# A change to a kernel

A Trainium2 kernel in Tile. Each change is traced through the code before it is run; then its result is given, and at the end why.

## The inputs

From the reference program:

~~~python
kernel_name = 'mk_seq_preln_d1_jaxref_r8_61decb'
_drawn_inputs = setup_inputs
def setup_inputs(seed: int=0):
    np.random.seed(seed)
    _w = jnp.asarray
    def _L0_attn_setup():
        import jax, jax.numpy as jnp
        import numpy as np
        import math
        NH, NKV, D = (32, 8, 128)
        def _alibi_slopes(n):
            cp2 = 2 ** math.floor(math.log2(n))
            base = 2.0 ** (-8.0 / cp2)
            slopes = base ** np.arange(1, cp2 + 1, dtype=np.float32)
            if cp2 != n:
                extra_base = 2.0 ** (-4.0 / cp2)
                extra = extra_base ** np.arange(1, 1 + 2 * (n - cp2), 2, dtype=np.float32)
                slopes = np.concatenate([slopes, extra])
            return slopes.astype(np.float32)
        key = jax.random.key(seed)
        k1, k2, k3 = jax.random.split(key, 3)
        B, S, H = (4, 128, 512)
        qkv_out = NH * D + 2 * NKV * D
        return {'hidden_states': jax.random.normal(k1, (B, S, H), jnp.float32) * 0.02, 'w_qkv': jax.random.normal(k2, (H, qkv_out), jnp.float32) * 0.02, 'w_o': jax.random.normal(k3, (NH * D, H), jnp.float32) * 0.02}
    _L0_attn_in = _L0_attn_setup()
    def _L0_ffn_setup():
        import jax, jax.numpy as jnp
        import numpy as np
        IN_F = 512
        OUT_F = 512
        N_CLUSTERS = 64
        THRESHOLD = 0.01
        TEMPERATURE = 0.1
        BATCH, SEQ = (4, 256)
        key = jax.random.key(seed)
        k1, k2, k3, k4, k5 = jax.random.split(key, 5)
        s = 1.0 / np.sqrt(IN_F)
        return {'input': jax.random.normal(k1, (BATCH, SEQ, IN_F), dtype=jnp.float32), 'weight': jax.random.normal(k2, (OUT_F, IN_F), dtype=jnp.float32) * s, 'bias': jax.random.uniform(k3, (OUT_F,), dtype=jnp.float32, minval=-s, maxval=s), 'centroids': jax.random.normal(k4, (N_CLUSTERS, IN_F), dtype=jnp.float32) * s, 'assignments': jax.random.randint(k5, (OUT_F,), 0, N_CLUSTERS, dtype=jnp.int32)}
    _L0_ffn_in = _L0_ffn_setup()
    _d = {'L0_attn_hidden_states': _L0_attn_in['hidden_states'], 'L0_attn_w_qkv': _L0_attn_in['w_qkv'], 'L0_attn_w_o': _L0_attn_in['w_o'], 'L0_ffn_weight': _L0_ffn_in['weight'], 'L0_ffn_bias': _L0_ffn_in['bias'], 'L0_ffn_centroids': _L0_ffn_in['centroids'], 'L0_ffn_assignments': _L0_ffn_in['assignments']}
    _x0 = _d['L0_attn_hidden_states']
    _d['L0_attn_hidden_states'] = jax.random.normal(jax.random.fold_in(jax.random.key(seed), 1), (8, 256, 512), dtype=_x0.dtype)
    del _x0
    return _d
def setup_inputs(seed=0):
    import zlib
    import numpy as np
    out = dict(_drawn_inputs(seed))
    spreads = {}
    factors = {'L0_ffn_bias': 3.354}
    for name, (base, spread) in spreads.items():
        noise = np.random.default_rng([zlib.crc32(name.encode()), seed]).standard_normal(out[name].shape)
        drawn = base * np.exp(spread * noise) if base else spread * noise
        out[name] = jnp.asarray(drawn.astype(out[name].dtype))
    for name, factor in factors.items():
        out[name] = (out[name] * factor).astype(out[name].dtype)
    return out
~~~

## The kernel

This version passes the check below.

~~~python
import math
from contextlib import ExitStack
import numpy as np
import concourse.bass as bass
import concourse.bacc as bacc
import concourse.tile as tile
from concourse import mybir
from concourse.bass import ts
from concourse.bass_utils import run_bass_kernel_spmd
from concourse.masks import make_identity
from concourse._compat import with_exitstack
F32 = mybir.dt.float32
I32 = mybir.dt.int32
AF = mybir.ActivationFunctionType
ALU = mybir.AluOpType
AX = mybir.AxisListType
PSUM = bass.MemoryType.PSUM
B, S, H = 8, 256, 512
NH, NKV, D = 32, 8, 128
G = NH // NKV
NCL = 64
P = 128
NC_H = H // P
PT_TOK = 2 * S
NPAIR = B // 2
TPP = PT_TOK // P
NT = B * S // P
EPS = 1e-5
THRESHOLD = 0.01
TEMPERATURE = 0.1
MASKED = 3.0e38
X2_BUFS = 8
def alibi_slopes(n):
    base = 2.0 ** (-8.0 / n)
    return [float(s) for s in base ** np.arange(1, n + 1, dtype=np.float32)]
def sqrt_distances():
    k = np.arange(P)[:, None]
    q = np.arange(S)[None, :]
    d = np.where(q >= k, np.sqrt(np.maximum(q - k, 0).astype(np.float32)), np.float32(MASKED))
    return np.ascontiguousarray(d.astype(np.float32))
@with_exitstack
def block_kernel(
    ctx: ExitStack,
    tc: tile.TileContext,
    x: bass.AP,
    w_qkv: bass.AP,
    w_o: bass.AP,
    w_ffn_t: bass.AP,
    ffn_bias: bass.AP,
    centroids_t: bass.AP,
    assignments: bass.AP,
    dist: bass.AP,
    out: bass.AP,
):
    nc = tc.nc
    xf = x.flatten_outer_dims()
    of = out.flatten_outer_dims()
    slopes = alibi_slopes(NH)
    ctx.enter_context(tc.manual_schedule())
    const = ctx.enter_context(tc.tile_pool(name="const", bufs=1))
    wpool = ctx.enter_context(tc.tile_pool(name="w", bufs=1))
    work = ctx.enter_context(tc.tile_pool(name="work", bufs=1))
    small = ctx.enter_context(tc.tile_pool(name="small", bufs=4))
    dram = ctx.enter_context(tc.tile_pool(name="dram", bufs=4, space=bass.MemoryType.DRAM))
    p_acc = ctx.enter_context(tc.tile_pool(name="p_acc", bufs=3, space=PSUM))
    p_long = ctx.enter_context(tc.tile_pool(name="p_long", bufs=1, space=PSUM))
    p_sc = ctx.enter_context(tc.tile_pool(name="p_sc", bufs=2, space=PSUM))
    p_tp = ctx.enter_context(tc.tile_pool(name="p_tp", bufs=1, space=PSUM))
    x2_hbm = [dram.tile([PT_TOK, H], F32, tag=f"x2_hbm{p}", name=f"x2_hbm{p}", bufs=1) for p in range(NPAIR - 2)]
    y_hbm = [dram.tile([PT_TOK, H], F32, tag=f"y_hbm{p}", name=f"y_hbm{p}", bufs=1) for p in range(NPAIR - 2)]
    alibi_hbm = [dram.tile([P, G * S], F32, tag=f"al_hbm{kv}", name=f"al_hbm{kv}", bufs=1) for kv in range(NKV)]
    sub = ALU.subtract
    gp, ve = nc.gpsimd.tensor_tensor, nc.vector.tensor_tensor
    def a_side(raw, s1, s2, s4):
        return dict(A11=raw[0], A12=raw[1], A21=raw[2], A22=raw[3], S1=s1, S2=s2, S3=raw[2], S4=s4)
    def b_side(raw, t1, t2, t4):
        return dict(B11=raw[0], B12=raw[1], B21=raw[2], B22=raw[3], T1=t1, T2=t2, T3=raw[1], T4=t4)
    def a_sums(tt, a, which="S1 S2 S3 S4"):
        for s in which.split():
            if callable(a[s]):
                a[s] = a[s]()
            if s == "S1":
                tt(a["S1"], a["A21"], a["A22"], ALU.add)
            elif s == "S2":
                tt(a["S2"], a["S1"], a["A11"], sub)
            elif s == "S3":
                tt(a["S3"], a["A11"], a["A21"], sub)
            else:
                tt(a["S4"], a["A12"], a["S2"], sub)
    def b_sums(tt, b, which="T1 T2 T3 T4"):
        for s in which.split():
            if callable(b[s]):
                b[s] = b[s]()
            if s == "T1":
                tt(b["T1"], b["B12"], b["B11"], sub)
            elif s == "T2":
                tt(b["T2"], b["B22"], b["T1"], sub)
            elif s == "T3":
                tt(b["T3"], b["B22"], b["B12"], sub)
            else:
                tt(b["T4"], b["B21"], b["T2"], sub)
    FACTORS = {1: ("A11", "B11"), 2: ("A12", "B21"), 3: ("S4", "B22"), 4: ("A22", "T4"),
               5: ("S1", "T1"), 6: ("S2", "T2"), 7: ("S3", "T3")}
    def strassen(name, tag, a, b, pairs, c, n):
        ps = {}
        def product(i, bank, first):
            mms = pairs(a[FACTORS[i][0]], b[FACTORS[i][1]])
            for j, (cols, lhsT, rhs) in enumerate(mms):
                nc.tensor.matmul(bank[:, cols], lhsT=lhsT, rhs=rhs, start=first and j == 0,
                                 stop=j == len(mms) - 1, skip_group_check=True)
        def like(bank, x):
            return bank[:, :n] if len(x.shape) == 2 else bank[:, :n].rearrange("p (e t) -> p e t", e=x.shape[1])
        def step(i):
            if i in (1, 5):
                pool, t = (p_long, tag) if i == 1 else (p_acc, "acc")
                ps[i] = pool.tile([P, 512], F32, tag=t, name=f"ps_{name}{'ac'[i == 5]}")
            if i in (1, 6, 7, 4):
                product(i, ps[1], i == 1)
                x = c[{1: 0, 6: 1, 7: 3, 4: 2}[i]]
                nc.scalar.copy(x, like(ps[1], x))
            elif i == 2:
                bank = p_acc.tile([P, 512], F32, tag="acc", name=f"ps_{name}b")
                product(2, bank, True)
                nc.vector.tensor_add(c[0], c[0], like(bank, c[0]))
            elif i == 5:
                product(5, ps[5], True)
                nc.vector.tensor_add(c[3], c[3], like(ps[5], c[3]))
            else:
                product(3, ps[5], False)
                nc.vector.tensor_add(c[1], c[1], like(ps[5], c[1]))
        return step
    x2 = {}
    def load_x2(t):
        x2[t] = work.tile([P, H], F32, tag="x2", name=f"x2_{t}", bufs=X2_BUFS)
        nc.sync.dma_start(x2[t], xf[ts(t, P), :])
    xn_sb = {}
    wv, wk, wq, wo = {}, {}, {}, {}
    HH = H // 2
    def load_wv(p, half, behind=None):
        w = wpool.tile([P, NC_H, 512], F32, tag="wv", name="wv")
        if behind is not None:
            nc.gpsimd.tensor_copy(w[:, 0, :1], behind[:, 0, :1])
        nc.sync.dma_start(
            w, w_qkv[:, (NH + NKV) * D + half * 512 : (NH + NKV) * D + (half + 1) * 512]
            .rearrange("(c p) n -> p c n", p=P))
        wv[p, half] = [w[:, 2 * k : 2 * k + 2, ts(m, HH)] for m in range(2) for k in range(2)]
    def load_w_ffn():
        w = wpool.tile([P, NC_H, H + NCL], F32, tag="wv", name="w_ffn")
        nc.sync.dma_start(w[:, :, :H], w_ffn_t.rearrange("(c p) n -> p c n", p=P))
        nc.sync.dma_start(w[:, :, H:], centroids_t.rearrange("(c p) n -> p c n", p=P))
        return w
    def load_wk(p, j):
        w = wpool.tile([P, NC_H, 2 * D], F32, tag="wk", name="wk")
        nc.sync.dma_start(
            w, w_qkv[:, (NH + 2 * j) * D : (NH + 2 * j + 2) * D].rearrange("(c p) n -> p c n", p=P))
        wk[p, j] = [w[:, 2 * k : 2 * k + 2, ts(m, D)] for m in range(2) for k in range(2)]
    def sum_weights(tt, blocks, at, n, which="S1 S2 S3 S4"):
        s = wpool.tile([P, 3, 2, n], F32, tag="e_t", name="e_t")
        blocks[at] = a_side(blocks[at], *(s[:, j] for j in range(3)))
        a_sums(tt, blocks[at], which)
    def load_wq(g):
        kv = g % NKV
        w = wpool.tile([P, NC_H, G * D], F32, tag="wq", name="wq", bufs=2)
        nc.sync.dma_start(
            w, w_qkv[:, kv * G * D : (kv + 1) * G * D].rearrange("(c p) n -> p c n", p=P))
        v = w.rearrange("p (k c) (e m d) -> p k c e m d", k=2, e=2, m=2)
        s = [lambda n=n, b=b: wpool.tile([P, 2, 2, D], F32, tag=f"wq_{n}", name=f"wq_{n}", bufs=b)
             for n, b in (("s1", 2), ("s2", 1), ("s4", 1))]
        wq[g] = a_side([v[:, k, :, :, m, :] for m in range(2) for k in range(2)], *s)
    def load_wo(g):
        kv = g % NKV
        w = wpool.tile([P, 2, 2, 2, HH], F32, tag="wo", name="wo", bufs=2)
        nc.sync.dma_start(
            w.rearrange("p e k n c -> p (e k) (n c)"),
            w_o[kv * G * D : (kv + 1) * G * D, :].rearrange("(h p) n -> p h n", p=P))
        t = [lambda n=n, b=b: wpool.tile([P, 2, HH], F32, tag=f"wo_{n}", name=f"wo_{n}", bufs=b)
             for n, b in (("t1", 2), ("t2", 1), ("t4", 1))]
        wo[g] = b_side([w[:, :, k, n, :] for k in range(2) for n in range(2)], *t)
    for i in range(TPP):
        load_x2(i)
    load_wk(0, 0)
    load_wq(0)
    eps = const.tile([P, 1], F32, name="eps")
    nc.gpsimd.memset(eps, EPS)
    ones = const.tile([P, P], F32, name="ones")
    nc.gpsimd.memset(ones, 1.0)
    ident = const.tile([P, P], F32, name="ident")
    make_identity(nc, ident)
    dist_sb = const.tile([P, S], F32, name="dist_sb")
    nc.gpsimd.dma_start(dist_sb, dist)
    hits_any = const.tile([P, NCL], F32, name="hits_any")
    nc.vector.memset(hits_any, 0.0)
    bias_bc = const.tile([P, H], F32, name="bias_bc")
    def norm_stats(*tiles):
        n = len(tiles)
        mv = small.tile([P, 2, 2], F32, tag="mv", name="mv", bufs=2)[:, :n]
        for j, t in enumerate(tiles):
            stats = small.tile([P, 6], F32, tag="stats", name=f"stats_{t}")
            nc.vector.bn_stats(stats, x2[t])
            nc.vector.bn_aggr(mv[:, j], stats)
        return mv, tiles
    def norm_root(found):
        mv, tiles = found
        rstd = small.tile([P, 2], F32, tag="rstd", name="rstd", bufs=2)[:, : len(tiles)]
        nc.scalar.activation(rstd, mv[:, :, 1], AF.Sqrt, bias=eps)
        return mv, tiles, rstd
    def norm_scale(found):
        mv, tiles, rstd = found
        nc.vector.reciprocal(rstd, rstd)
        shift = small.tile([P, 2], F32, tag="shift", name="shift", bufs=2)[:, : len(tiles)]
        nc.vector.scalar_tensor_tensor(shift, mv[:, :, 0], -1.0, rstd, ALU.mult, ALU.mult)
        return tiles, rstd, shift
    def norm_write(found, tags=("xn", "xn")):
        tiles, rstd, shift = found
        for j, t in enumerate(tiles):
            xn = xn_sb[t] = work.tile([P, H], F32, tag=tags[j], name=f"xn_{t}", bufs=2)
            nc.scalar.activation(xn, x2[t], AF.Identity, bias=shift[:, j : j + 1], scale=rstd[:, j : j + 1])
    def normalise(found, tags=("xn", "xn")):
        norm_write(norm_scale(norm_root(found)), tags)
    def transpose_into(dst, xn, t, tp=None, copy=nc.scalar.copy):
        if tp is None:
            tp = p_tp.tile([P, 512], F32, tag="tp", name=f"tpx_{t}")
        for c in range(NC_H):
            nc.tensor.transpose(tp[:, ts(c, P)], xn[:, ts(c, P)], ident)
        copy(dst, tp.rearrange("p (c q) -> p c q", c=NC_H))
    xT = {}
    xB = {}
    def norm_tile(p, i, **kw):
        if i == 0:
            xT[p] = work.tile([P, NC_H, PT_TOK], F32, tag="xT", name="xT", bufs=2)
        t = p * TPP + i
        transpose_into(xT[p][:, :, ts(i, P)], xn_sb[t], t, **kw)
    def sum_x(p, which):
        if p in xB:
            b_sums(ve, xB[p], which)
            return
        s = work.tile([P, 3, 2, S], F32, tag="xT_t", name="xT_t")
        xB[p] = b_side([xT[p][:, 2 * k : 2 * k + 2, ts(n, S)] for k in range(2) for n in range(2)],
                       *(s[:, j] for j in range(3)))
        b_sums(ve, xB[p], which)
    kT_sb, qT_sb, v_sb = {}, {}, {}
    def project_v(p, half, i):
        if i == 0:
            v_sb[p, half] = work.tile([P, TPP, 512], F32, tag="v", name="v", bufs=2)
        v = v_sb[p, half]
        return strassen("v", "aw", wv[p, half], xB[p],
                        lambda w, x: [(slice(0, HH), x[:, c, ts(i, P)], w[:, c, :]) for c in range(2)],
                        [v[:, n * 2 + i, ts(m, HH)] for m in range(2) for n in range(2)], HH)
    def project_k(p, j):
        kT = kT_sb[p, j] = work.tile([P, 2, PT_TOK], F32, tag="kT", name="kT", bufs=2)
        return strassen("k", "aw", wk[p, j], xB[p],
                        lambda w, x: [(slice(0, S), w[:, c, :], x[:, c, :]) for c in range(2)],
                        [kT[:, m, ts(n, S)] for m in range(2) for n in range(2)], S)
    def project_q(g):
        qT = qT_sb[g] = work.tile([P, G, PT_TOK], F32, tag="qT", name="qT", bufs=2)
        v = qT.rearrange("p (e m) t -> p e m t", m=2)
        return strassen("q", "aq", wq[g], xB[g // NKV],
                        lambda w, x: [(ts(e, S), w[:, c, e, :], x[:, c, :]) for e in range(2) for c in range(2)],
                        [v[:, :, m, ts(n, S)] for m in range(2) for n in range(2)], 512)
    bias_sb = {}
    def alibi_bias(g):
        p, kv = divmod(g, NKV)
        t = bias_sb[g] = work.tile([P, G, S], F32, tag="alibi", name="alibi", bufs=2)
        if p == 0:
            for h in range(G):
                nc.gpsimd.tensor_scalar(t[:, h, :], dist_sb, -slopes[kv * G + h], None, ALU.mult)
            nc.sync.dma_start(alibi_hbm[kv], t.rearrange("p h q -> p (h q)"))
        else:
            nc.sync.dma_start(t.rearrange("p h q -> p (h q)"), alibi_hbm[kv])
    K0, K1 = G * S, G * P
    J0, J1 = K0 // 32, K1 // 32
    s_sb, inv_sb, bc_sb = {}, {}, {}
    def scores(u, i):
        g, bb = divmod(u, 2)
        qT, kT = qT_sb[g], kT_sb[g // NKV, g % NKV // 2][:, g % 2, :]
        t0 = bb * S
        bias = bias_sb[g]
        if i == 0:
            s_sb[u] = work.tile([P, K0 + K1], F32, tag="s", name="s", bufs=3)
        s = s_sb[u]
        sc = p_sc.tile([P, 512], F32, tag="sc", name="sc")
        if i < 2:
            hh = 2 * i
            nc.tensor.matmul(sc, lhsT=kT[:, t0 : t0 + P], rhs=qT[:, hh : hh + 2, t0 : t0 + S],
                             start=True, stop=True)
            nc.vector.scalar_tensor_tensor(
                s[:, hh * S : (hh + 2) * S], sc, D ** -0.5,
                bias[:, hh : hh + 2, :].rearrange("p h q -> p (h q)"), ALU.mult, ALU.add)
        else:
            nc.tensor.matmul(sc, lhsT=kT[:, t0 + P : t0 + S], rhs=qT[:, :, t0 + P : t0 + S],
                             start=True, stop=True)
            nc.vector.scalar_tensor_tensor(
                s[:, K0:].rearrange("p (h q) -> p h q", h=G), sc.rearrange("p (h q) -> p h q", h=G),
                D ** -0.5, bias[:, :, :P], ALU.mult, ALU.add)
    def over_keys(s, r, which, op):
        a, b = which * J0, 2 * J0 + which * J1
        first, second = r[:, a : a + J0], r[:, b : b + J1]
        nc.vector.tensor_reduce(first, s[:, :K0].rearrange("p (j q) -> p j q", q=32), AX.X, op, apply_transpose=True)
        nc.vector.tensor_reduce(second, s[:, K0:].rearrange("p (j q) -> p j q", q=32), AX.X, op, apply_transpose=True)
        late = first.rearrange("p (h i) -> p h i", h=G)[:, :, 4:8]
        nc.vector.tensor_tensor(late, late, second.rearrange("p (h i) -> p h i", h=G), op)
    def over_quadrants(u, r, has_max, has_sum):
        lo, hi = (0 if has_max else J0), (2 * J0 if has_sum else J0)
        tp = p_tp.tile([P, 512], F32, tag="tp", name="tp_r")
        nc.tensor.transpose(tp[:hi, :P], r[:, :hi], ident)
        row = small.tile([2 * J0, 32], F32, tag="row", name="row", bufs=2)
        for on, a, op in ((has_max, 0, ALU.max), (has_sum, J0, ALU.add)):
            if on:
                nc.vector.tensor_reduce(row[a : a + J0], tp[a : a + J0, :P].rearrange("j (c q) -> j q c", q=32),
                                        AX.X, op)
        if has_sum:
            nc.vector.reciprocal(row[J0:], row[J0:])
        hbm = dram.tile([2 * J0, 32], F32, tag="row_hbm", name="row_hbm")
        nc.sync.dma_start(hbm[lo:hi], row[lo:hi])
        for on, i in ((has_max, 0), (has_sum, 1)):
            if on:
                if i == 0 or u == 0:
                    bc_sb[u] = work.tile([P, 2, G, S], F32, tag="bc", name="bc")
                to = bc_sb[min(u, NU - 1)][:, i if u < NU else 0]
                if i == 1:
                    inv_sb[u - 1] = to
                nc.sync.dma_start(to.rearrange("p h q -> p (h q)"),
                                  hbm[ts(i, J0)].rearrange("j q -> (j q)").partition_broadcast(P))
    def subtract_max(u, i):
        s, mx = s_sb[u], bc_sb[u][:, 0]
        if i == 0:
            k0 = s[:, :K0].rearrange("p (h q) -> p h q", h=G)
            gp(k0, k0, mx, sub)
        else:
            k1 = s[:, K0:].rearrange("p (h q) -> p h q", h=G)
            ve(k1, k1, mx[:, :, P:], sub)
    o_sb = {}
    def attend(u, e):
        g, bb = divmod(u, 2)
        p, kv = divmod(g, NKV)
        v = v_sb[p, kv // 4]
        vc = ts(kv % 4, D)
        i0 = bb * 2
        pT, inv = s_sb[u], inv_sb[u]
        if e == 0:
            oT = work.tile([P, 2, 2, 2, P], F32, tag="oT", name="oT")
            o_s = work.tile([P, 3, 2, P], F32, tag="o_s", name="o_s")
            o_sb[u] = oT, a_side([oT[:, :, k, m, :] for m in range(2) for k in range(2)],
                                 *(o_s[:, j] for j in range(3)))
        oT = o_sb[u][0]
        hh = 2 * e
        av = p_acc.tile([P, 512], F32, tag="acc", name="av")
        av3 = av.rearrange("p (h q) -> p h q", h=2)
        nc.tensor.matmul(av, lhsT=v[:, i0, vc], rhs=pT[:, hh * S : (hh + 2) * S], start=True, stop=False)
        nc.tensor.matmul(av3[:, :, P:S], lhsT=v[:, i0 + 1, vc],
                         rhs=pT[:, K0 + hh * P : K0 + (hh + 2) * P].rearrange("p (h q) -> p h q", h=2),
                         start=False, stop=True)
        ve(oT[:, e].rearrange("p k m q -> p k (m q)"), av3, inv[:, hh : hh + 2, :], ALU.mult)
    late_adds = []
    def project_out(u):
        direct = u == NU - 1
        g, bb = divmod(u, 2)
        a, b = o_sb[u][1], wo[g]
        t = g // NKV * TPP + bb * 2
        c11, c12, c21, c22 = (x2[t + m][:, ts(n, HH)] for m in range(2) for n in range(2))
        snap = None if direct else work.tile([P, 3, HH], F32, tag="snap", name="snap")
        ps = {}
        def product(i, bank, first):
            x, y = a[FACTORS[i][0]], b[FACTORS[i][1]]
            for e in range(2):
                nc.tensor.matmul(bank[:, :HH], lhsT=x[:, e, :], rhs=y[:, e, :], start=first and e == 0,
                                 stop=e == 1, skip_group_check=True)
        def step(i):
            if i in (1, 6, 7, 4):
                if i == 1:
                    ps[1] = p_long.tile([P, 512], F32, tag="aw", name="ps_oa")
                product(i, ps[1], i == 1)
                if i == 4:
                    nc.vector.tensor_add(c21, c21, ps[1][:, :HH])
                else:
                    j, c = {1: (0, c11), 6: (1, c12), 7: (2, c22)}[i]
                    if direct:
                        nc.vector.tensor_add(c, c, ps[1][:, :HH])
                        return
                    nc.scalar.copy(snap[:, j], ps[1][:, :HH])
                    late_adds.append((c, snap[:, j]))
            elif i == 2:
                bank = p_acc.tile([P, 512], F32, tag="acc", name="ps_ob")
                product(2, bank, True)
                nc.vector.tensor_add(c11, c11, bank[:, :HH])
            else:
                if i == 5:
                    ps[5] = p_acc.tile([P, 512], F32, tag="acc", name="ps_oc")
                product(i, ps[5], i == 5)
                c = c22 if i == 5 else c12
                nc.vector.tensor_add(c, c, ps[5][:, :HH])
        return step
    def flush_adds():
        for c, s in late_adds:
            gp(c, c, s, ALU.add)
        late_adds.clear()
    y_sb, xnT_sb, stores = {}, {}, []
    def ffn_transpose(t, tag="xnT", **kw):
        xnT_sb[t] = work.tile([P, NC_H, P], F32, tag=tag, name=f"xnT_{tag}")
        transpose_into(xnT_sb[t], xn_sb[t], t, **kw)
    ffn_sb = {}
    SPLIT = (1, 2, 3)
    def ffn_product(t, w, at, n, bank, chunks=range(NC_H)):
        for c in chunks:
            nc.tensor.matmul(bank[:, :n], lhsT=xnT_sb[t][:, c, :], rhs=w[:, c, at : at + n],
                             start=c == 0, stop=c == NC_H - 1)
    def ffn_logits_product(t, w_ffn, pool=p_sc, tag="sc"):
        lg = pool.tile([P, 512], F32, tag=tag, name="lg")
        ffn_product(t, w_ffn, H, NCL, lg)
        ffn_sb[t] = lg[:, :NCL]
    def ffn_dense(t, w_ffn, chunks=range(NC_H), pool=p_acc, tag="acc"):
        if 0 in chunks:
            y_sb[t] = [pool.tile([P, 512], F32, tag=tag, name="ps_f")]
        ffn_product(t, w_ffn, 0, H, y_sb[t][0], chunks)
    def ffn_second(t, w_ffn):
        second = p_sc.tile([P, 512], F32, tag="sc", name="ps_lg")
        ffn_product(t, w_ffn, HH, HH + NCL, second)
        ffn_sb[t] = second[:, HH : HH + NCL]
        y_sb[t] = [None, second[:, :HH]]
    def ffn_first(t, w_ffn):
        first = p_acc.tile([P, 512], F32, tag="acc", name="ps_f")
        ffn_product(t, w_ffn, 0, HH, first)
        y_sb[t][0] = first[:, :HH]
    def ffn_max(t):
        lg = ffn_sb[t]
        nmax = small.tile([P, 1], F32, tag="cmax", name="cmax")
        nc.vector.tensor_reduce(nmax, lg, AX.X, ALU.max, negate=True)
        nc.vector.tensor_scalar(nmax, nmax, 1.0 / TEMPERATURE, None, ALU.mult)
        ffn_sb[t] = lg, nmax
    def ffn_exp(t, e=None):
        lg, nmax = ffn_sb[t]
        if e is None:
            e = small.tile([P, NCL], F32, tag="e", name="e", bufs=3)
        esum = small.tile([P, 1], F32, tag="esum", name="esum")
        nc.scalar.activation(e, lg, AF.Exp, bias=nmax, scale=1.0 / TEMPERATURE, accum_out=esum)
        ffn_sb[t] = e, esum
    def ffn_bias_add(t, y=None):
        if y is None:
            y = work.tile([P, H], F32, tag="y", name="y", bufs=2)
        n = H // len(y_sb[t])
        for h, ps in enumerate(y_sb[t]):
            nc.vector.tensor_add(y[:, ts(h, n)], ps, bias_bc[:, ts(h, n)])
        y_sb[t] = y
    def ffn_hits(t):
        e, esum = ffn_sb[t]
        nc.vector.reciprocal(esum, esum)
        nc.vector.tensor_scalar(e, e, esum, THRESHOLD, ALU.mult, ALU.is_gt)
        nc.vector.tensor_tensor(hits_any, hits_any, e, ALU.max)
    def ffn_qsel(t):
        qsel = small.tile([P, 1], F32, tag="qsel", name="qsel")
        nc.vector.tensor_reduce(qsel, ffn_sb[t][0], AX.X, ALU.max)
        ffn_sb[t] = qsel
    def ffn_end(t):
        p, i = divmod(t, TPP)
        y, qsel = y_sb[t], ffn_sb[t]
        if t in SPLIT:
            nc.vector.tensor_scalar(y, y, qsel, None, ALU.mult)
        else:
            nc.vector.scalar_tensor_tensor(y, y, qsel, x2[t], ALU.mult, ALU.add)
        if p < NPAIR - 2:
            stores.append((y_hbm[p][ts(i, P), :], y))
            stores.append((x2_hbm[p][ts(i, P), :], x2[t]))
    NG = NPAIR * NKV
    NU = 2 * NG
    SPP = 2 * NKV
    onehot = const.tile([NCL, H], F32, name="onehot")
    def load_assignments():
        asg = work.tile([NCL, H], I32, tag="y", name="asg", bufs=2)
        nc.sync.dma_start(asg, assignments.partition_broadcast(NCL))
        return asg
    def onehot_of_columns(asg):
        wrap = work.tile([NCL, H], F32, tag="y", name="wrap", bufs=2)
        nc.vector.tensor_copy(onehot, asg)
        nc.vector.tensor_scalar(wrap, onehot, 0.0, float(NCL), ALU.is_lt, ALU.mult)
        nc.vector.tensor_add(onehot, onehot, wrap)
        nc.vector.tensor_scalar(onehot, onehot, 0.0, float(NCL - 1), ALU.max, ALU.min)
        cid_i = const.tile([NCL, 1], I32, name="cid_i")
        nc.gpsimd.iota(cid_i, pattern=[[0, 1]], base=0, channel_multiplier=1)
        cid = const.tile([NCL, 1], F32, name="cid")
        nc.vector.tensor_copy(cid, cid_i)
        nc.vector.tensor_scalar(onehot, onehot, cid, None, ALU.is_equal)
    warm = small.tile([P, 1], F32, tag="qsel", name="warm")
    nc.scalar.activation(warm, eps, AF.Sqrt)
    tp1 = p_sc.tile([P, 512], F32, tag="sc", name="tpx_1")
    tp2 = p_sc.tile([P, 512], F32, tag="sc", name="tpx_2")
    for i in range(14):
        nc.tensor.matmul(tp1[:, :P], lhsT=ones, rhs=ones, start=True, stop=True)
    found01 = norm_stats(0, 1)
    normalise(found01)
    found23 = norm_stats(2, 3)
    norm_tile(0, 0)
    sum_x(0, "")
    found23 = norm_root(found23)
    norm_tile(0, 1, tp=tp1, copy=nc.vector.tensor_copy)
    norm_write(norm_scale(found23), tags=("y", "y"))
    alibi_bias(0)
    sum_weights(gp, wk, (0, 0), D, "S1")
    load_wv(0, 0, wk[0, 0]["S1"])
    a_sums(gp, wk[0, 0], "S2 S3 S4")
    a_sums(gp, wq[0], "S1 S2")
    load_wq(1)
    load_wo(0)
    nc.sync.dma_start(bias_bc, ffn_bias.partition_broadcast(P))
    k, q = project_k(0, 0), project_q(0)
    k(1)
    norm_tile(0, 2, tp=tp2, copy=nc.vector.tensor_copy)
    norm_tile(0, 3)
    k(2)
    sum_x(0, "T1 T2 T3 T4")
    a_sums(gp, wq[0], "S3 S4")
    q(1), q(2), k(6), k(7), k(5), k(4), k(3)
    sum_weights(ve, wv, (0, 0), HH)
    q(6), q(7), q(5), q(4), q(3)
    a_sums(gp, wq[1], "S1 S2 S3")
    w_ffn = None
    y_late = None
    back = []
    last = NT - TPP
    first_late = last - TPP
    found = None
    for u in range(NU + 2):
        g, bb = divmod(u, 2)
        p, kv = divmod(g, NKV)
        slot = u % SPP
        own, old, out_ = u < NU, 0 < u <= NU, u >= 2
        more_q, more_p = own and g + 1 < NG, own and p + 1 < NPAIR
        r = small.tile([P, 2 * (J0 + J1)], F32, tag="r", name="r", bufs=2) if own or old else None
        nothing = lambda i: None
        if own:
            scores(u, 0)
            scores(u, 1)
        flush_adds()
        if bb == 0 and g >= 1:
            b_sums(gp, wo[g - 1], "T2 T4")
        if 0 < u < NU:
            subtract_max(u - 1, 0)
        e, qq = nothing, nothing
        if own and slot in (0, 1, 8, 9):
            e = project_v(p, slot // 8, bb)
        elif own and slot in (3, 7, 11):
            e = project_k(p, (slot + 1) // 4)
        elif more_p and slot == 15:
            e = project_k(p + 1, 0)
        if more_q:
            if bb == 0:
                q = project_q(g + 1)
            qq = q
        ww = {}
        def w(*steps):
            for i in steps:
                if out_:
                    if i == 1:
                        ww[0] = project_out(u - 2)
                    ww[0](i)
        t_ffn = None
        if own and 3 <= slot < 7 and 0 < p < NPAIR - 1:
            t_ffn = (p - 1) * TPP + slot - 3
        if u >= NU - 2:
            t_ffn = first_late + u - (NU - 2)
        def f(part):
            if t_ffn is not None:
                if part == 0:
                    ffn_transpose(t_ffn)
                elif part == 1:
                    ffn_second(t_ffn, w_ffn)
                elif part == 1.5:
                    ffn_first(t_ffn, w_ffn)
                    ffn_max(t_ffn)
                    ffn_exp(t_ffn)
                elif part == 2:
                    ffn_bias_add(t_ffn, y_late[:, t_ffn % TPP, :] if t_ffn >= first_late else None)
                else:
                    ffn_hits(t_ffn)
                    ffn_qsel(t_ffn)
                    ffn_end(t_ffn)
        t_norm = None
        if more_p and slot in (10, 11):
            t_norm = (p + 1) * TPP + 2 * (slot - 10)
        elif own and p > 0 and slot in (2, 4) and p < NPAIR - 1:
            t_norm = (p - 1) * TPP + slot - 2
        elif u in (NU - 3, NU - 1):
            t_norm = (NPAIR - 2) * TPP + u - (NU - 3)
            if u == NU - 3:
                found_late = norm_stats(t_norm + 2, t_norm + 3)
        def norm(part):
            nonlocal found
            if t_norm is not None:
                found = (lambda _: norm_stats(t_norm, t_norm + 1), norm_root, norm_scale, norm_write)[part](found)
        def max_and_old():
            scores(u, 2)
            over_keys(s_sb[u], r, 0, ALU.max)
            if old:
                subtract_max(u - 1, 1)
            if u > 0 and slot in (0, 8):
                a_sums(ve, wv[p, slot // 8], "S3 S4")
        def more_sums():
            if more_p and slot == 14:
                sum_x(p + 1, "T3 T4")
        def exp_old():
            if old:
                nc.scalar.activation(s_sb[u - 1], s_sb[u - 1], AF.Exp)
        def sum_old():
            if old:
                over_keys(s_sb[u - 1], r, 1, ALU.add)
        alone = u == 0 or NU - 2 <= u < NU
        def rows_max():
            if alone:
                over_quadrants(u, r, True, False)
        def rows():
            if old:
                over_quadrants(u, r, own and not alone, True)
        def behind_rows():
            f(3)
            norm(2)
            if own and (slot == 7 or slot == 15 and more_p):
                sum_weights(ve, wv, (p, 1) if slot == 7 else (p + 1, 0), HH, "S1 S2")
            if more_p and slot == 13:
                sum_x(p + 1, "T1 T2")
        def av(i):
            if out_:
                attend(u - 2, i)
                if i == 1:
                    a_sums(gp, o_sb[u - 2][1])
        def x(i):
            if more_p and slot in (11, 12):
                norm_tile(p + 1, 2 * (slot - 11) + i)
        if bb == 0 and own:
            qq(1), e(1), max_and_old(), e(2), f(0), av(0), e(6), exp_old(), av(1), more_sums(), f(1), rows_max(), f(1.5), e(7), qq(2)
            if u == 4:
                onehot_of_columns(asg)
            f(2), norm(0), e(5), e(4), qq(6), e(3), x(0), w(1), x(1), sum_old(), w(5, 6), norm(1), qq(7), w(2)
            rows(), behind_rows(), w(7, 3), norm(3), w(4)
        elif u < NU - 1:
            e(1), qq(4), e(2), max_and_old(), f(0), e(6), av(0), exp_old(), e(7), av(1), f(1), f(1.5), e(5), qq(5)
            f(2), norm(0), e(4), e(3), x(0), w(1), x(1), sum_old(), w(5, 6), norm(1), qq(3), w(2)
            rows(), behind_rows()
            if u == NU - 3:
                found_late = norm_scale(norm_root(found_late))
            w(7, 3), norm(3), w(4)
        elif own:
            max_and_old(), f(0), av(0), exp_old(), av(1), rows_max(), f(1), f(1.5)
            f(2), w(1), sum_old(), w(5, 6), w(2)
            rows(), subtract_max(u, 0), subtract_max(u, 1)
            w(7)
            norm_write(found_late)
            nc.scalar.activation(s_sb[u], s_sb[u], AF.Exp)
            w(3), w(4)
            t_old = t_ffn
        elif bb == 0:
            sum_old(), av(0), av(1), f(0), f(1), rows()
            ffn_hits(t_old), ffn_qsel(t_old), ffn_end(t_old)
            f(1.5), w(1, 5), f(2), w(6, 2, 7)
            flush_adds()
            w(3, 4), f(3)
            found = norm_root(norm_stats(last, last + 1))
        else:
            av(0), f(0), norm_write(norm_scale(found), tags=("y", "y")), av(1), f(1)
            ffn_max(t_ffn), ffn_exp(t_ffn)
            w(1, 2, 5, 6, 3)
            found = norm_root(norm_stats(last + 2))
            w(7)
            ffn_transpose(last, "bc"), ffn_transpose(last + 1, "snap")
            norm_write(norm_scale(found))
            w(4)
            normalise(norm_stats(last + 3))
            ffn_first(t_ffn, w_ffn), f(2), f(3)
        for dst, src in stores:
            nc.sync.dma_start(dst, src)
        stores.clear()
        if bb == 0:
            if own and g + 2 < NG:
                load_wq(g + 2)
            if more_q:
                alibi_bias(g + 1)
                a_sums(gp, wq[g + 1], "S4")
            if slot in (2, 6, 10) and own or more_p and slot == 14:
                sum_weights(gp, wk, (p + (slot == 14), (slot + 2) // 4 % 4), D)
        else:
            if own and g + 2 < NG:
                a_sums(gp, wq[g + 2], "S1 S2 S3")
            if own:
                b_sums(gp, wo[g], "T1 T3")
            if more_q:
                load_wo(g + 1)
        if own and slot in (0, 4, 8):
            load_wk(p, slot // 4 + 1)
        if more_p and slot == 12:
            load_wk(p + 1, 0)
        if own and slot == 1 and 0 < p < NPAIR - 1 or u == NU - 6:
            w_ffn = load_w_ffn()
        if own and slot == (6 if 0 < p < NPAIR - 1 else 4):
            load_wv(p, 1)
        if more_p and slot == 10:
            load_wv(p + 1, 0)
        if more_p and slot == 8:
            for i in range(TPP):
                load_x2((p + 1) * TPP + i)
        if u == 2:
            asg = load_assignments()
        if u == NU - 3:
            y_late = work.tile([P, TPP, H], F32, tag="v", name="y_late", bufs=2)
        if u == NU:
            for i, (tag, pool) in enumerate((("xT", work), ("wq", wpool))):
                both = []
                for hbm in (x2_hbm[i], y_hbm[i]):
                    t = pool.tile([P, TPP, H], F32, tag=tag, name=f"back_{tag}", bufs=2)
                    nc.sync.dma_start(t, hbm.rearrange("(i p) h -> p i h", p=P))
                    both.append(t)
                back.append(both)
            y_last = [work.tile([P, 2, H], F32, tag=tag, name=f"y_{tag}", bufs=2) for tag in ("kT", "alibi")]
    y_of = lambda i: y_last[i // 2][:, i % 2, :]
    ffn_logits_product(last, w_ffn, p_long, "aq")
    ffn_transpose(last + 2, copy=nc.vector.tensor_copy)
    ffn_logits_product(last + 1, w_ffn)
    ffn_max(last), ffn_exp(last)
    ffn_transpose(last + 3, "o_s", tp=p_acc.tile([P, 512], F32, tag="acc", name="tpx_late"), copy=nc.vector.tensor_copy)
    ffn_max(last + 1), ffn_exp(last + 1)
    ffn_logits_product(last + 2, w_ffn), ffn_logits_product(last + 3, w_ffn)
    ffn_max(last + 2), ffn_exp(last + 2)
    ffn_hits(last)
    ffn_max(last + 3), ffn_exp(last + 3, work.tile([P, NCL], F32, tag="kT", name="e_last", bufs=2))
    ffn_dense(last, w_ffn, (0, 1))
    for i in (1, 2, 3):
        ffn_hits(last + i)
    cnt = p_tp.tile([P, 512], F32, tag="tp", name="cnt")
    nc.tensor.matmul(cnt[:NCL, :P], lhsT=hits_any, rhs=ones, start=True, stop=True)
    csel = work.tile([NCL, P], F32, tag="oT", name="csel")
    nc.vector.tensor_scalar(csel, cnt[:NCL, :P], 0.0, None, ALU.is_gt)
    ffn_dense(last + 1, w_ffn, (0,))
    rsel = p_tp.tile([P, 512], F32, tag="tp", name="rsel")
    nc.tensor.matmul(rsel, lhsT=csel, rhs=onehot, start=True, stop=True)
    ffn_dense(last, w_ffn, (2, 3))
    for i in (2, 3, 0):
        ffn_qsel(last + i)
    for i in (2, 3):
        nc.scalar.activation(y_of(i), bias_bc, AF.Copy, scale=ffn_sb[last + i])
        gp(y_of(i), y_of(i), x2[last + i], ALU.add)
    ffn_qsel(last + 1)
    ffn_dense(last + 1, w_ffn, (1, 2, 3))
    rsel_sb = work.tile([P, H], F32, tag="s", name="rsel_sb", bufs=3)
    nc.scalar.copy(rsel_sb, rsel)
    ffn_dense(last + 2, w_ffn, pool=p_long, tag="aw")
    ffn_dense(last + 3, w_ffn)
    for t in SPLIT:
        xt, yt = back[0][0][:, t, :], back[0][1][:, t, :]
        gp(yt, yt, rsel_sb, ALU.mult)
        gp(xt, xt, yt, ALU.add)
        nc.gpsimd.dma_start(of[ts(t, P), :], xt)
    xt, yt = back[1]
    nc.vector.copy_predicated(xt, rsel.bitcast(I32).unsqueeze(1).to_broadcast([P, TPP, H]), yt)
    nc.scalar.dma_start(of[PT_TOK : 2 * PT_TOK, :].rearrange("(i p) h -> p i h", p=P), xt)
    for n, t in enumerate((8, 9, 10, last, 11, last + 1, 0, last + 2, last + 3)):
        p, i = divmod(t, TPP)
        if t in (last, last + 1):
            ffn_bias_add(t, y_of(i)), ffn_end(t)
        if t >= last + 2:
            nc.vector.scalar_tensor_tensor(y_of(i), y_sb[t][0], ffn_sb[t], y_of(i), ALU.mult, ALU.add)
        if p < NPAIR - 2:
            xt, yt = back[p][0][:, i, :], back[p][1][:, i, :]
        else:
            xt, yt = x2[t], y_of(i) if t >= last else y_sb[t]
        nc.vector.copy_predicated(xt, rsel.bitcast(I32), yt)
        (nc.sync if n % 2 == 0 else nc.scalar).dma_start(of[ts(t, P), :], xt)
def kernel(**inputs):
    arrays = {
        "x": np.ascontiguousarray(inputs["L0_attn_hidden_states"]),
        "w_qkv": np.ascontiguousarray(inputs["L0_attn_w_qkv"]),
        "w_o": np.ascontiguousarray(inputs["L0_attn_w_o"]),
        "w_ffn_t": np.ascontiguousarray(np.asarray(inputs["L0_ffn_weight"]).T),
        "ffn_bias": np.ascontiguousarray(inputs["L0_ffn_bias"]),
        "centroids_t": np.ascontiguousarray(np.asarray(inputs["L0_ffn_centroids"]).T),
        "assignments": np.ascontiguousarray(inputs["L0_ffn_assignments"]),
        "dist": sqrt_distances(),
    }
    nc = bacc.Bacc("TRN2", target_bir_lowering=False, num_devices=1)
    args = [
        nc.dram_tensor(f"in_{name}", a.shape, mybir.dt.from_np(a.dtype), kind="ExternalInput").ap()
        for name, a in arrays.items()
    ]
    args.append(nc.dram_tensor("out_0", (B, S, H), F32, kind="ExternalOutput").ap())
    with tile.TileContext(nc) as tc:
        block_kernel(tc, *args)
    r = run_bass_kernel_spmd(nc, [{f"in_{name}": a for name, a in arrays.items()}], core_ids=[0])
    return r.results[0]["out_0"]
~~~

## The check

Each version is built for the chip and then run in the instruction-level simulator with its race detector on. The run must end, and the outputs must be finite and agree with the reference within bounds. A version can fail by a data race, a semaphore race, a deadlock, NaN or inf, wrong values, a read of memory that it has not written, or a refusal by the build. The simulator fills memory that was never written with NaN and refuses most reads of bytes that still belong to an earlier tile. Tile gives a tile its slot at its first write; tiles of one tag take their slots in the order in which the code first writes them, while other ready work may be reordered; a deadlock over slots is found when the kernel is built.

## Change 1, to the kernel above

~~~diff
--- before.py
+++ after.py
@@ -111,9 +111,12 @@
         def like(bank, x):
             return bank[:, :n] if len(x.shape) == 2 else bank[:, :n].rearrange("p (e t) -> p e t", e=x.shape[1])
         def step(i):
-            if i in (1, 5):
+            if i in (1, "5p") or i == 5 and 5 not in ps:
+                at = 1 if i == 1 else 5
                 pool, t = (p_long, tag) if i == 1 else (p_acc, "acc")
-                ps[i] = pool.tile([P, 512], F32, tag=t, name=f"ps_{name}{'ac'[i == 5]}")
+                ps[at] = pool.tile([P, 512], F32, tag=t, name=f"ps_{name}{'ac'[at == 5]}")
+                if at == 5:
+                    product(5, ps[5], True)
             if i in (1, 6, 7, 4):
                 product(i, ps[1], i == 1)
                 x = c[{1: 0, 6: 1, 7: 3, 4: 2}[i]]
@@ -123,9 +126,8 @@
                 product(2, bank, True)
                 nc.vector.tensor_add(c[0], c[0], like(bank, c[0]))
             elif i == 5:
-                product(5, ps[5], True)
                 nc.vector.tensor_add(c[3], c[3], like(ps[5], c[3]))
-            else:
+            elif i == 3:
                 product(3, ps[5], False)
                 nc.vector.tensor_add(c[1], c[1], like(ps[5], c[1]))
         return step
@@ -210,10 +212,13 @@
         shift = small.tile([P, 2], F32, tag="shift", name="shift", bufs=2)[:, : len(tiles)]
         nc.vector.scalar_tensor_tensor(shift, mv[:, :, 0], -1.0, rstd, ALU.mult, ALU.mult)
         return tiles, rstd, shift
-    def norm_write(found, tags=("xn", "xn")):
+    def norm_write(found, tags=("xn", "xn"), by_vector=False):
         tiles, rstd, shift = found
         for j, t in enumerate(tiles):
             xn = xn_sb[t] = work.tile([P, H], F32, tag=tags[j], name=f"xn_{t}", bufs=2)
+            if by_vector:
+                nc.vector.tensor_scalar(xn, x2[t], rstd[:, j : j + 1], shift[:, j : j + 1], ALU.mult, ALU.add)
+                continue
             nc.scalar.activation(xn, x2[t], AF.Identity, bias=shift[:, j : j + 1], scale=rstd[:, j : j + 1])
     def normalise(found, tags=("xn", "xn")):
         norm_write(norm_scale(norm_root(found)), tags)
@@ -485,14 +490,15 @@
     tp2 = p_sc.tile([P, 512], F32, tag="sc", name="tpx_2")
     for i in range(14):
         nc.tensor.matmul(tp1[:, :P], lhsT=ones, rhs=ones, start=True, stop=True)
-    found01 = norm_stats(0, 1)
-    normalise(found01)
+    found0 = norm_root(norm_stats(0))
+    found1 = norm_root(norm_stats(1))
+    norm_write(norm_scale(found0))
+    norm_write(norm_scale(found1), by_vector=True)
     found23 = norm_stats(2, 3)
     norm_tile(0, 0)
     sum_x(0, "")
-    found23 = norm_root(found23)
-    norm_tile(0, 1, tp=tp1, copy=nc.vector.tensor_copy)
-    norm_write(norm_scale(found23), tags=("y", "y"))
+    norm_tile(0, 1, tp=tp1)
+    norm_write(norm_scale(norm_root(found23)), tags=("y", "y"))
     alibi_bias(0)
     sum_weights(gp, wk, (0, 0), D, "S1")
     load_wv(0, 0, wk[0, 0]["S1"])
@@ -502,15 +508,15 @@
     load_wo(0)
     nc.sync.dma_start(bias_bc, ffn_bias.partition_broadcast(P))
     k, q = project_k(0, 0), project_q(0)
-    k(1)
+    k(1), k(2)
     norm_tile(0, 2, tp=tp2, copy=nc.vector.tensor_copy)
     norm_tile(0, 3)
-    k(2)
-    sum_x(0, "T1 T2 T3 T4")
+    sum_x(0, "T1 T2")
     a_sums(gp, wq[0], "S3 S4")
-    q(1), q(2), k(6), k(7), k(5), k(4), k(3)
-    sum_weights(ve, wv, (0, 0), HH)
-    q(6), q(7), q(5), q(4), q(3)
+    q(1), q(2)
+    sum_x(0, "T3 T4")
+    k("5p"), q(6), k(6), q(7), k(7), k(5), q(4), k(4)
+    q_first = q
     a_sums(gp, wq[1], "S1 S2 S3")
     w_ffn = None
     y_late = None
@@ -532,10 +538,10 @@
         flush_adds()
         if bb == 0 and g >= 1:
             b_sums(gp, wo[g - 1], "T2 T4")
-        if 0 < u < NU:
+        if 1 < u < NU:
             subtract_max(u - 1, 0)
         e, qq = nothing, nothing
-        if own and slot in (0, 1, 8, 9):
+        if own and u > 0 and slot in (0, 1, 8, 9):
             e = project_v(p, slot // 8, bb)
         elif own and slot in (3, 7, 11):
             e = project_k(p, (slot + 1) // 4)
@@ -589,7 +595,7 @@
         def max_and_old():
             scores(u, 2)
             over_keys(s_sb[u], r, 0, ALU.max)
-            if old:
+            if u > 1:
                 subtract_max(u - 1, 1)
             if u > 0 and slot in (0, 8):
                 a_sums(ve, wv[p, slot // 8], "S3 S4")
@@ -597,7 +603,7 @@
             if more_p and slot == 14:
                 sum_x(p + 1, "T3 T4")
         def exp_old():
-            if old:
+            if u > 1:
                 nc.scalar.activation(s_sb[u - 1], s_sb[u - 1], AF.Exp)
         def sum_old():
             if old:
@@ -624,7 +630,16 @@
         def x(i):
             if more_p and slot in (11, 12):
                 norm_tile(p + 1, 2 * (slot - 11) + i)
-        if bb == 0 and own:
+        if u == 0:
+            k(3), max_and_old()
+            sum_weights(ve, wv, (0, 0), HH, "")
+            e = project_v(0, 0, 0)
+            q_first("5p"), e(1), e(2), q_first(5), q_first(3), rows_max()
+            a_sums(ve, wv[0, 0])
+            qq(1), e(6), qq(2), e(7), e(5), qq(6), e(4), e(3), qq(7)
+            subtract_max(0, 0), subtract_max(0, 1)
+            nc.scalar.activation(s_sb[0], s_sb[0], AF.Exp)
+        elif bb == 0 and own:
             qq(1), e(1), max_and_old(), e(2), f(0), av(0), e(6), exp_old(), av(1), more_sums(), f(1), rows_max(), f(1.5), e(7), qq(2)
             if u == 4:
                 onehot_of_columns(asg)
@@ -647,23 +662,32 @@
             w(3), w(4)
             t_old = t_ffn
         elif bb == 0:
-            sum_old(), av(0), av(1), f(0), f(1), rows()
+            sum_old(), av(0), f(0), av(1), f(1), rows()
+            ffn_first(t_ffn, w_ffn), w(1, 5)
+            ffn_max(t_ffn), ffn_exp(t_ffn)
+            f(2), w(6)
+            flush_adds()
             ffn_hits(t_old), ffn_qsel(t_old), ffn_end(t_old)
-            f(1.5), w(1, 5), f(2), w(6, 2, 7)
+            w(2, 7)
             flush_adds()
-            w(3, 4), f(3)
-            found = norm_root(norm_stats(last, last + 1))
+            w(3, 4)
+            found = norm_stats(last, last + 1)
+            t_old = t_ffn
         else:
-            av(0), f(0), norm_write(norm_scale(found), tags=("y", "y")), av(1), f(1)
+            av(0), f(0)
+            found = norm_scale(norm_root(found))
+            av(1), norm_write(found, tags=("y", "y")), f(1)
+            ffn_hits(t_old), ffn_qsel(t_old), ffn_end(t_old)
             ffn_max(t_ffn), ffn_exp(t_ffn)
             w(1, 2, 5, 6, 3)
             found = norm_root(norm_stats(last + 2))
             w(7)
-            ffn_transpose(last, "bc"), ffn_transpose(last + 1, "snap")
+            ffn_transpose(last, "bc")
+            ffn_transpose(last + 1, "snap", tp=p_long.tile([P, 512], F32, tag="aq", name="tpx_late"))
             norm_write(norm_scale(found))
             w(4)
             normalise(norm_stats(last + 3))
-            ffn_first(t_ffn, w_ffn), f(2), f(3)
+            ffn_first(t_ffn, w_ffn)
         for dst, src in stores:
             nc.sync.dma_start(dst, src)
         stores.clear()
@@ -709,58 +733,69 @@
                 back.append(both)
             y_last = [work.tile([P, 2, H], F32, tag=tag, name=f"y_{tag}", bufs=2) for tag in ("kT", "alibi")]
     y_of = lambda i: y_last[i // 2][:, i % 2, :]
-    ffn_logits_product(last, w_ffn, p_long, "aq")
-    ffn_transpose(last + 2, copy=nc.vector.tensor_copy)
-    ffn_logits_product(last + 1, w_ffn)
+    copy = nc.vector.tensor_copy
+    ffn_logits_product(last, w_ffn)
+    ffn_transpose(last + 2, copy=copy)
+    ffn_bias_add(last - 1, y_late[:, TPP - 1, :])
+    ffn_logits_product(last + 1, w_ffn, p_long, "aq")
+    ffn_transpose(last + 3, "o_s", tp=p_acc.tile([P, 512], F32, tag="acc", name="tpx_late"), copy=copy)
     ffn_max(last), ffn_exp(last)
-    ffn_transpose(last + 3, "o_s", tp=p_acc.tile([P, 512], F32, tag="acc", name="tpx_late"), copy=nc.vector.tensor_copy)
     ffn_max(last + 1), ffn_exp(last + 1)
-    ffn_logits_product(last + 2, w_ffn), ffn_logits_product(last + 3, w_ffn)
+    ffn_logits_product(last + 2, w_ffn, p_long, "aw"), ffn_logits_product(last + 3, w_ffn)
+    ffn_hits(last - 1), ffn_qsel(last - 1)
     ffn_max(last + 2), ffn_exp(last + 2)
-    ffn_hits(last)
+    ffn_hits(last), ffn_hits(last + 1)
     ffn_max(last + 3), ffn_exp(last + 3, work.tile([P, NCL], F32, tag="kT", name="e_last", bufs=2))
     ffn_dense(last, w_ffn, (0, 1))
-    for i in (1, 2, 3):
-        ffn_hits(last + i)
+    ffn_hits(last + 2), ffn_hits(last + 3)
     cnt = p_tp.tile([P, 512], F32, tag="tp", name="cnt")
     nc.tensor.matmul(cnt[:NCL, :P], lhsT=hits_any, rhs=ones, start=True, stop=True)
+    for i in (0, 1):
+        ffn_qsel(last + i)
     csel = work.tile([NCL, P], F32, tag="oT", name="csel")
     nc.vector.tensor_scalar(csel, cnt[:NCL, :P], 0.0, None, ALU.is_gt)
-    ffn_dense(last + 1, w_ffn, (0,))
     rsel = p_tp.tile([P, 512], F32, tag="tp", name="rsel")
     nc.tensor.matmul(rsel, lhsT=csel, rhs=onehot, start=True, stop=True)
-    ffn_dense(last, w_ffn, (2, 3))
-    for i in (2, 3, 0):
+    for i in (2, 3):
         ffn_qsel(last + i)
-    for i in (2, 3):
-        nc.scalar.activation(y_of(i), bias_bc, AF.Copy, scale=ffn_sb[last + i])
-        gp(y_of(i), y_of(i), x2[last + i], ALU.add)
-    ffn_qsel(last + 1)
-    ffn_dense(last + 1, w_ffn, (1, 2, 3))
+    for i in range(TPP):
+        nc.vector.scalar_tensor_tensor(y_of(i), bias_bc, ffn_sb[last + i], x2[last + i], ALU.mult, ALU.add)
+    ffn_end(last - 1)
+    ffn_dense(last, w_ffn, (2, 3)), ffn_dense(last + 1, w_ffn), ffn_dense(last + 2, w_ffn)
+    for h, (pool, tag) in enumerate(((p_acc, "acc"), (p_sc, "sc"))):
+        half = pool.tile([P, 512], F32, tag=tag, name="ps_f")
+        ffn_product(last + 3, w_ffn, h * HH, HH, half)
+        y_sb[last + 3] = y_sb.get(last + 3, []) + [half[:, :HH]]
     rsel_sb = work.tile([P, H], F32, tag="s", name="rsel_sb", bufs=3)
-    nc.scalar.copy(rsel_sb, rsel)
-    ffn_dense(last + 2, w_ffn, pool=p_long, tag="aw")
-    ffn_dense(last + 3, w_ffn)
-    for t in SPLIT:
+    def choose(t, mask, xt, yt, queue, cols=slice(0, H)):
+        if t >= last:
+            for ps in y_sb[t] if len(y_sb[t]) == 1 else [y_sb[t][cols.start // HH]]:
+                nc.vector.scalar_tensor_tensor(yt[:, cols], ps, ffn_sb[t], yt[:, cols], ALU.mult, ALU.add)
+        nc.vector.copy_predicated(xt[:, cols], mask[:, cols].bitcast(I32), yt[:, cols])
+        queue.dma_start(of[ts(t, P), cols], xt[:, cols])
+    def choose_split(t, queue):
         xt, yt = back[0][0][:, t, :], back[0][1][:, t, :]
         gp(yt, yt, rsel_sb, ALU.mult)
         gp(xt, xt, yt, ALU.add)
-        nc.gpsimd.dma_start(of[ts(t, P), :], xt)
+        queue.dma_start(of[ts(t, P), :], xt)
+    sp, act = nc.sync, nc.scalar
+    choose(8, rsel, x2[8], y_sb[8], sp)
+    choose(9, rsel, x2[9], y_sb[9], sp)
+    nc.scalar.copy(rsel_sb, rsel)
+    choose(10, rsel_sb, x2[10], y_sb[10], act)
+    choose(11, rsel_sb, x2[11], y_sb[11], sp)
+    choose_split(SPLIT[0], act)
     xt, yt = back[1]
-    nc.vector.copy_predicated(xt, rsel.bitcast(I32).unsqueeze(1).to_broadcast([P, TPP, H]), yt)
-    nc.scalar.dma_start(of[PT_TOK : 2 * PT_TOK, :].rearrange("(i p) h -> p i h", p=P), xt)
-    for n, t in enumerate((8, 9, 10, last, 11, last + 1, 0, last + 2, last + 3)):
-        p, i = divmod(t, TPP)
-        if t in (last, last + 1):
-            ffn_bias_add(t, y_of(i)), ffn_end(t)
-        if t >= last + 2:
-            nc.vector.scalar_tensor_tensor(y_of(i), y_sb[t][0], ffn_sb[t], y_of(i), ALU.mult, ALU.add)
-        if p < NPAIR - 2:
-            xt, yt = back[p][0][:, i, :], back[p][1][:, i, :]
-        else:
-            xt, yt = x2[t], y_of(i) if t >= last else y_sb[t]
-        nc.vector.copy_predicated(xt, rsel.bitcast(I32), yt)
-        (nc.sync if n % 2 == 0 else nc.scalar).dma_start(of[ts(t, P), :], xt)
+    nc.vector.copy_predicated(xt, rsel_sb.bitcast(I32).unsqueeze(1).to_broadcast([P, TPP, H]), yt)
+    sp.dma_start(of[PT_TOK : 2 * PT_TOK, :].rearrange("(i p) h -> p i h", p=P), xt)
+    choose(0, rsel_sb, back[0][0][:, 0, :], back[0][1][:, 0, :], act)
+    choose_split(SPLIT[1], act)
+    choose(last, rsel_sb, x2[last], y_of(0), sp)
+    choose(last + 1, rsel_sb, x2[last + 1], y_of(1), sp)
+    choose_split(SPLIT[2], act)
+    choose(last + 2, rsel_sb, x2[last + 2], y_of(2), sp)
+    choose(last + 3, rsel_sb, x2[last + 3], y_of(3), act, slice(0, HH))
+    choose(last + 3, rsel_sb, x2[last + 3], y_of(3), sp, slice(HH, H))
 def kernel(**inputs):
     arrays = {
         "x": np.ascontiguousarray(inputs["L0_attn_hidden_states"]),
~~~

### Trace

**Step 1. The diff, hunk by hunk.**
- `strassen`: a new step `"5p"` allocates ps[5] (tag `acc`) and issues product 5; step 5 does so only if ps lacks 5.
- `norm_write`: `by_vector` uses `nc.vector.tensor_scalar` with two [P,1] scalars.
- Prologue: tiles 0 and 1 get separate statistics (`mv`, `rstd`, `shift`, bufs 2); `norm_tile(0, 1, tp=tp1)` now copies on ScalarE.
- k/q order: k(2) earlier; T3, T4 later; k(3) and q's 5p, 5, 3 move into u == 0; the `wv` sums move there too.
- Loop: `subtract_max` and Exp of unit 0 move from u=1 to u=0; u=0 gets its own branch.
- u=64 and u=65: FFN tiles 9, 10, 11 finish later; `ffn_transpose(last + 1)` uses `p_long` "aq".
- Tail: `ffn_bias_add(11)`, hits, qsel and `ffn_end(11)` leave the loop; tags `sc`, `aq`, `aw`, `acc`, `e`, `esum`, `qsel` are used in a new order; `choose` and `choose_split` replace the output loop.

**Step 2. Steps 5p/5/3.** Does ps[5] keep its group? `"5p"` passes the first `if`, sets `at = 5`, calls `product(5, ps[5], True)`, then matches no later arm. k runs 5p, 6, 7, 5, 4, 3: c[3] is written by step 7's copy before step 5 adds, and step 3 accumulates with `first` False. The Trainium skill says a start flag clears the written bits of its whole bank; each PSUM tile here has its own bank, so the product 6, 7 and 4 matmuls in "aw" leave ps[5] alone. For callers without 5p, `5 not in ps` makes step 5 allocate and multiply. Sound.

**Step 3. Early reads of x.** k(1) and k(2) read B11 and B21, which are tokens 0-255, from tiles 0 and 1; both were transposed by `norm_tile(0, 0)` and `(0, 1)`. k("5p") needs S1 and T1; q(7) needs T3, and k(4) needs T4, all emitted before. T3 overwrites B12 after T1 has read it.

**Step 4. u = 0.** Scores of unit 0 need kT block c0 (k(1), k(2)) and qT blocks c0 and c2 (q(2), q(4)); all precede the loop. k(3) reads wk's S4 in `e_t` before `a_sums(ve, wv[0, 0])` first writes the next `e_t`. q_first(3) reads wq[0]'s S4 before wq[1]'s S4, written after the branch. `acc` (3 slots): k2, q2, k5, then q5 after k2 frees, e2, qq2, e5; each has a reader already emitted. `q` is rebound by `project_q(1)`, but `q_first` keeps the old closure. `rows_max()` fills bc_sb[0] before `subtract_max(0, 0)`; at u=1 the guards `1 < u` and `u > 1` skip a second subtraction and Exp. `wv[0,0]` gets its dict from `sum_weights(..., "")` before `project_v`.

**Step 5. Normalisation slots.** `mv`: stats 0, stats 1, then stats (2,3) as a third tile; the first is read by `norm_scale(found0)`, emitted earlier. Operands of the vector form are both fp32 [P,1], which satisfies the same-dtype rule for two pointer scalars.

**Step 6. u = 64.** NU = 64, last = 12, first_late = 8, so t_ffn is 10 and t_old is 9. `acc` goes av, av, ps_f(10), ps_oc, ps_ob; av's readers are emitted already. Two `flush_adds()` apply snaps 0 and 1, then snap 2, and precede `norm_stats(last, last + 1)`. x2[12], x2[13] are final there.

**Step 7. u = 65.** Tile 10 gets hits, qsel and `ffn_end`; its y was bias-added at u=64. "aq" has had no user since the last project_q. `ffn_first(11)` runs, but f(2) and f(3) for 11 are gone, so qsel of 11 is not yet made. x2[14] is complete after steps 1, 2, 5, 6, 3.

**Step 8. Tail slots of `e`, `esum`, `sc`.** `e` has 3: e_14 takes the place of e_11, whose last reader `ffn_qsel(last - 1)` is emitted before `ffn_exp(last + 2)`. esum_15 can use esum_11's slot. lg(15) in `sc` follows `ffn_bias_add(last - 1, ...)`, which frees ps_lg(11).

**Step 9. `qsel`.** `small.tile([P, 1], F32, tag="qsel", name="qsel")` has no `bufs`, so it takes the pool's 4. Are there at most four alive?
- `ffn_qsel(last - 1)`: qsel_11, last read in `ffn_end(last - 1)`.
- `for i in (0, 1)`: qsel_12, qsel_13, last read in `choose(last...)` and `choose(last + 1...)`.
- `for i in (2, 3)`: qsel_14, qsel_15, last read in the later `choose` calls.

`ffn_end(last - 1)` stands after the loop writing qsel_14 and qsel_15 and after four `scalar_tensor_tensor` calls. When qsel_15 is first written, 11, 12, 13 and 14 hold all four slots. The first release in the written order is qsel_11's, by `ffn_end(11)`, a VectorE instruction written later. VectorE's queue is strict FIFO by the Trainium skill, and `tc.manual_schedule()` asks for the written order: the reduce waits for a release that sits behind it on the same engine. The earlier code ran f(3) for 11 inside u=65, so it had exactly four (12 to 15).

Could reordering save it? `ffn_end(11)` has its inputs ready (y, qsel_11, x2[11]), so a scheduler free to move it ahead would clear the cycle. What `manual_schedule` allows is not printed; its name points to program order.

**Step 10. `acc` in the tail.** ffn_dense(12), (13), (14) take all three, and the half for tile 15 needs a fourth. Its release comes from `choose(last...)` on VectorE, emitted later, while the waiter is TensorE. That reader does not depend on tile 15, so with per-engine order it only stalls; this also relies on later code releasing a slot.

**Step 11. Remaining outputs.** `choose` reads rsel for tiles 8 and 9, then rsel_sb after its copy; the half-column form indexes y_sb[15][0] and [1], both filled. No wrong value appears.

**Step 12. Weighing.** The arithmetic and early reads hold. The one fault found is tag `qsel`: five live tiles on four slots, the fifth's write ahead of the freeing read on VectorE. In written order this is certain, and it would be found when the kernel is built. The forecast is a deadlock; the remaining doubt is whether the scheduler may pull `ffn_end(11)` forward.

Verdict before the run: it deadlocks (chance of passing: 17 in 100).

### Result

The version deadlocked.

~~~text
DeadlockException: Deadlock detected!
Tile qsel_8638 (needed by I-8639, InstTensorReduce from kernel.py::456) is waiting for a slot of tag 'qsel' (without tag= or offset=, a tile's tag is its name) of pool 'small' (bufs=4); all of that tag's slots are held by qsel_8597, qsel_8628, qsel_8630, qsel_8636.
Tile ps_f_8657 (needed by I-8658, InstMatmult from kernel.py::410) is waiting for a slot of tag 'acc' of pool 'p_acc' (bufs=3); all of that tag's slots are held by ps_f_8617, ps_f_8647, ps_f_8652.
If the tiles on a line above must be live at the same time, raise bufs= for their tag or give some of them another tag.
  line 816, in kernel: with tile.TileContext(nc) as tc:
~~~

## Trying a fix

Step 9 found it: `qsel_8638` is tile 15's, and 8597, 8628, 8630 and 8636 are those of tiles 11 to 14. TensorE's `ps_f_8657` line follows: its `acc` release is queued on the blocked VectorE. `ffn_end(last - 1)` must precede the fifth write.

~~~diff
--- before.py
+++ after.py
@@ -757,9 +757,9 @@
     rsel = p_tp.tile([P, 512], F32, tag="tp", name="rsel")
     nc.tensor.matmul(rsel, lhsT=csel, rhs=onehot, start=True, stop=True)
+    ffn_end(last - 1)
     for i in (2, 3):
         ffn_qsel(last + i)
     for i in range(TPP):
         nc.vector.scalar_tensor_tensor(y_of(i), bias_bc, ffn_sb[last + i], x2[last + i], ALU.mult, ALU.add)
-    ffn_end(last - 1)
     ffn_dense(last, w_ffn, (2, 3)), ffn_dense(last + 1, w_ffn), ffn_dense(last + 2, w_ffn)
     for h, (pool, tag) in enumerate(((p_acc, "acc"), (p_sc, "sc"))):
~~~

`ffn_end(last - 1)` needs only its biased y, its own `qsel` and `x2[11]`, all ready, and now frees a slot before tile 15 asks. At most four `qsel` tiles live. The fourth `acc` request still waits for `choose(last, ...)`, but that VectorE read needs nothing from tile 15. No space is added. What remains is a race or wrong value that the failed build hid; none shows in the code. Chance of passing: 87 in 100.

The patched version passed the check.

The run confirms that, with `ffn_end(last - 1)` ahead of the `(2, 3)` loop, the build finishes and the outputs agree; the patched version was not run on a chip. The patch cures the fault for the check. It gives up only the later place of that one VectorE instruction, so the writes of qsel 14 and 15 now follow it. A count of 5 for the whole tag, set in `ffn_qsel` and on the `warm` tile that shares the tag, should also supply the slot; no run tested that.

## Why change 1 failed

The rule that decides the case comes from the code and the result: tiles of one tag share its `bufs`, here the pool's 4, and under this kernel's `tc.manual_schedule()` a first write on VectorE that waits for a slot cannot be released by a read written behind it on VectorE. Before the change, `f(3)` finished tile 11 inside the last loop trip, so only tiles 12 to 15 needed a slot together in the tail.

On a chip. The build stops while the instructions are being ordered, so no program exists and nothing reaches a chip.

The trace in hindsight. The forecast was right, and step 9 decided it: its count of held `qsel` slots is the one in the message.

Step 10 holds as well. Its statement that the `acc` wait alone "only stalls" is borne out, since the patched version keeps those lines and builds; it is no second fault.

Step 9 left one point to unprinted behaviour: what `manual_schedule` lets the scheduler reorder. The result settles that `ffn_end(11)` was not pulled ahead.

To carry over. When a change delays a tile's last reader, list the tiles of its tag at each first write up to that reader and compare with `bufs`, counting a default taken from the pool. A write that needs one slot more, ahead of the freeing read on the same engine, is a cycle under a `manual_schedule` that orders that engine.
